# A change to a kernel

A Trainium2 kernel in raw Bass. Each change is traced through the code before it is run; then its result is given, and at the end why.

## The inputs

From the reference program:

~~~python
kernel_name = 'mk_perceiver_d1_seqx_r2_c8b27d'
~~~

The reference program's inputs, by name, type and shape:

~~~text
x: float32 [1, 512, 512]
ctx_1024: float32 [1, 8192, 512]
fside_BxSxS2_0: float32 [1, 512, 8192]
L0_xattn_Wq: float32 [512, 512]
L0_xattn_bq: float32 [512]
L0_xattn_Wk: float32 [512, 512]
L0_xattn_bk: float32 [512]
L0_xattn_Wv: float32 [512, 512]
L0_xattn_bv: float32 [512]
L0_xattn_beta_risk: float32 []
L0_xattn_beta_prio: float32 []
L0_xattn_beta_impl: float32 []
L0_attn_W_qkv: float32 [1536, 512]
L0_attn_b_qkv: float32 [1536]
L0_ffn_gate_w: float32 [8, 512]
L0_ffn_experts_gate_up: float32 [8, 1408, 512]
L0_ffn_experts_down: float32 [8, 512, 704]
L0_ffn_shared_gate_w: float32 [1408, 512]
L0_ffn_shared_up_w: float32 [1408, 512]
L0_ffn_shared_down_w: float32 [512, 1408]
L0_ffn_shared_expert_gate_w: float32 [1, 512]
~~~

## The kernel

This version passes the check below. Parts that the changes do not touch are left out, as marked.

~~~python
import itertools
from contextlib import ExitStack
import concourse.bass as bass
from concourse import mybir
F32 = mybir.dt.float32
F32R = mybir.dt.float32r
ALU = mybir.AluOpType
ACT = mybir.ActivationFunctionType
AX_X = mybir.AxisListType.X
P = 128
D = 512
S = 512
T = 8192
KC = D // P
ST = S // P
CT = T // P
U = 4
E = 8
NI = 704
SH = 11
LEAD = 8
CH = 3
WIDE = (256, 256, 192)
HALF = NI - 5 * P
MORE = 7
NU = E + MORE
RAW = 6
EPS = 1e-5
SCALE = float(D) ** -0.5
NEG = -1.0e30
HL = 3
LATE = 4 * KC
LATE_FROM = 16
EARLY = 48
KEY = 6
GROUP = 4
AHEAD = 2
WARM = 8
WARM3 = (1, 3)
R2 = 4
DOWN = tuple(reversed(range(ST)))
# ... lines 42 to 47 stand in the diff
    with ExitStack() as scope:
        KB = 1024
        base = 16512
        def at(name, shape, dt, kb):
            return nc.alloc_sbuf_tensor_at(name, shape, dt, offset=base + int(kb * KB))
        def sem(name):
            return scope.enter_context(nc.semaphore(name))
        x = at("x", [P, ST, D], F32, 0)
        ident = at("ident", [P, P], F32, 8)
        ones = at("ones", [P, P], F32, 8.5)
        causal = at("causal", [P, P], F32, 9)
        lower = at("lower", [P, E * E], F32, 9.5)
        gate = at("gate", [P, KC, E + 1], F32, 9.75)
        cols = at("cols", [P, 20], F32, 10)
        stats = at("stats", [P, ST, 6], F32, 10.125)
        eps = at("eps", [P, 1], F32, 10.21875)
        mv = at("mv", [P, ST, 2], F32, 10.25)
        std = at("std", [P, ST], F32, 10.3125)
        rstd = at("rstd", [P, ST], F32, 10.34375)
        beta = at("beta", [P, 1], F32, 10.375)
        mcol = at("mcol", [P, ST], F32, 10.40625)
        nbias = at("nbias", [P, ST], F32, 10.4375)
        rowsum = at("rowsum", [P, ST], F32, 10.46875)
        rinv = at("rinv", [P, ST], F32, 10.5)
        betas = at("betas", [P, 3], F32, 10.53125)
        lg = at("lg", [P, ST, E + 1], F32, 10.5625)
# ... lines 74 to 80 stand in the diff
        first_row = at("first_row", [P, E], F32, 11.84375)
        extra_row = at("extra_row", [P, E], F32, 11.875)
        home_s = at("home_s", [P, 1], mybir.dt.int32, 11.90625)
        gate_col = at("gate_col", [P, ST], F32, 10.90625)
        mcol_hi = at("mcol_hi", [P, ST], F32R, 10.9375)
        mcol_lo = at("mcol_lo", [P, ST], F32R, 10.96875)
        qk_hi = at("qk_hi", [P, KC, S], F32R, 12)
        qk_lo = at("qk_lo", [P, KC, S], F32R, 20)
        runmax = at("runmax", [P, S], F32, 28)
        ident_r = at("ident_r", [P, P], F32R, 204)
        shift_b = at("shift_b", [P, S], F32, 28)
        shift_a = at("shift_a", [P, S], F32, 30)
        ring1 = at("ring1", [P, U, 2, D], F32, 32)
        ring2 = at("ring2", [P, R2, 2, D], F32, 48)
        c_hi = at("c_hi", [P, 2, D], F32R, 68)
        c_lo = at("c_lo", [P, 2, D], F32R, 72)
        d_hi = [at(f"d_hi{s}", [P, 2, D], F32R, kb) for s, kb in enumerate((64, 12))]
        d_lo = [at(f"d_lo{s}", [P, 2, D], F32R, kb) for s, kb in enumerate((20, 24))]
        p32 = [at(f"p32{s}", [P, 2, S], F32, kb) for s, kb in enumerate((32, 40))]
        p_hi = [at(f"p_hi{s}", [P, 2, S], F32R, kb) for s, kb in enumerate((36, 44))]
        p_lo = [at(f"p_lo{s}", [P, 2, S], F32R, kb) for s, kb in enumerate((16, 68))]
        expsum = at("expsum", [P, 2, S], F32, 72)
        att = at("att", [P, CT, S], F32, 76)
        factor = at("factor", [P, S], F32, 204)
        wq_hi = at("wq_hi", [P, KC, D], F32R, 76)
        wq_lo = at("wq_lo", [P, KC, D], F32R, 84)
        wk_hi = at("wk_hi", [P, KC, D], F32R, 92)
        wk_lo = at("wk_lo", [P, KC, D], F32R, 100)
# ... lines 109 to 131 left out
        late_l = at("late_l", [P, LATE, D], F32R, 140)
        ln = at("ln", [P, ST, D], F32, 174)
        lnT_hi = at("lnT_hi", [P, KC, S], F32R, 182)
        lnT_lo = at("lnT_lo", [P, KC, S], F32R, 64)
        cT_hi = at("cT_hi", [P, KC, S], F32R, 190)
        cT_lo = at("cT_lo", [P, KC, S], F32R, 56)
        aq_hi = at("aq_hi", [P, KC, S], F32R, 12)
        aq_lo = at("aq_lo", [P, KC, S], F32R, 56)
        ak_hi = at("ak_hi", [P, KC, S], F32R, 20)
        ak_lo = at("ak_lo", [P, KC, S], F32R, 190)
        v32 = at("v32", [P, 2, D], F32, 28)
        v_hi = at("v_hi", [P, ST, D], F32R, 32)
        v_lo = at("v_lo", [P, ST, D], F32R, 48)
        probs = at("probs", [P, ST, S], F32, 40)
        pT_hi = at("pT_hi", [P, ST, S], F32R, 64)
        pT_lo = at("pT_lo", [P, ST, S], F32R, 144)
        bqkv_b = at("bqkv_b", [P, D], F32, 198)
        w_hi = [at(f"w_hi{s}", [P, 3, D], F32R, kb) for s, kb in enumerate((160, 24, 36))]
        w_lo = [at(f"w_lo{s}", [P, 3, D], F32R, kb) for s, kb in enumerate((166, 30, 42))]
        h_hi = at("h_hi", [P, 2, S], F32R, 48)
        h_lo = at("h_lo", [P, 2, S], F32R, 52)
        gated = at("gated", [P, 2, S], F32, 56)
        hid32 = at("hid32", [P, 2, S], F32, 60)
        raw = at("raw", [P, RAW, 3, D], F32, 72)
        raw_u = [at(f"raw_u{c}", [P, KC, 2 * WIDE[c]], F32, kb) for c, kb in enumerate((108, 116, 124))]
        raw_d = [at(f"raw_d{c}", [P, 2, D], F32, kb) for c, kb in enumerate((130, 134, 138))]
        wu_hi = [at(f"wu_hi{c}", [P, KC, 2 * WIDE[c]], F32R, kb) for c, kb in enumerate((142, 64, 102))]
        wu_lo = [at(f"wu_lo{c}", [P, KC, 2 * WIDE[c]], F32R, kb) for c, kb in enumerate((198, 72, 84))]
# ... lines 160 to 166 stand in the diff
        xg_lo = at("xg_lo", [P, KC, P], F32R, 80)
        l_hi = at("l_hi", [P, KC, S], F32R, 182)
        l_lo = at("l_lo", [P, KC, S], F32R, 190)
        gated_e = at("gated_e", [P, CH, 2 * P], F32, 56)
        hid_e = at("hid_e", [P, CH, 2 * P], F32, 60)
        hh_e = at("hh_e", [P, CH, 2 * P], F32R, 48)
        hl_e = at("hl_e", [P, CH, 2 * P], F32R, 52)
        cmp_gt = at("cmp_gt", [P, ST, E * E], F32, 64)
        cmp_ge = at("cmp_ge", [P, ST, E * E], F32, 65)
        slot_row = at("slot_row", [P, P], F32, 68)
        chosen = at("chosen", [P, 2, ST, E], F32, 68.5)
        carried = at("carried", [P, 2, ST, E], F32, 68.75)
        in_extra = at("in_extra", [P, ST, E], F32, 69)
        row_by = at("row_by", [P, ST, E], F32, 69.125)
        which_e = at("which_e", [P, MORE, E], F32, 69.25)
        hot = at("hot", [P, MORE, CH, E], F32, 69.5)
        token_col = at("token_col", [P, ST], F32, 71)
        counts = at("counts", [P, (ST + 1) * E], F32, 151)
        over = at("over", [P, CH, E], F32, 151.1875)
        extra_of = at("extra_of", [P, E], F32, 151.28125)
        extra_from = at("extra_from", [P, E], F32, 151.3125)
        rank_of = at("rank_of", [P, CH, E], F32, 151.34375)
        hot_e = at("hot_e", [P, MORE, E], F32, 151.4375)
        which32 = at("which32", [P, MORE], F32, 151.65625)
        which = at("which", [P, MORE], mybir.dt.int32, 151.6875)
        last_expert = at("last_expert", [P, 1], mybir.dt.int32, 11.625)
        last32 = at("last32", [P, 1], F32, 11.65625)
# ... lines 194 to 201 stand in the diff
        ones16 = at("ones16", [P, P], mybir.dt.bfloat16, 204.25)
        taken16 = at("taken16", [P, ST, E], mybir.dt.bfloat16, 204.5)
        nmr = at("nmr", [P, ST], F32, 204.75)
        blank = at("blank", [P, D // 2], F32, 206)
        ones_r = at("ones_r", [P, P], F32R, 207)
        slots = nc.dram_tensor("slots", (NU * P, ROW), F32, kind="Internal").ap()
        home = nc.dram_tensor("home", (2 * S + 1, D), F32, kind="Internal").ap()
        key_bias_row = nc.dram_tensor("key_bias_row", (1, D), F32, kind="Internal").ap()
        ps = scope.enter_context(nc.psum_tensor("ps", [P, 8, 512], F32))
        def turned_hidden(c):
            return ps[:, 3 + c, 0:2 * P]
        def gate_bank(n):
            return (n + (n >= LEAD)) % 2
        end_bank = (gate_bank(SH - 2), 2 + gate_bank(SH - 2))
        key_loaded = sem("key_loaded")
        weights_loaded = [sem(f"weights_loaded{k}") for k in range(KC)]
        wv_loaded, wqkv_loaded, bqkv_loaded, out_stored = sem("wv_loaded"), sem("wqkv_loaded"), sem("bqkv_loaded"), sem("out_stored")
        x_loaded = [sem(f"x_loaded{st}") for st in range(ST)]
        ring1_full = [sem(f"ring1_full{s}") for s in range(U)]
        ring2_full = [sem(f"ring2_full{s}") for s in range(R2)]
        raw_full = [sem(f"raw_full{s}") for s in range(RAW)]
        pool_step, dve_step = sem("pool_step"), sem("dve_step")
        consts_ready = sem("consts_ready")
        var_ready, std_ready, ln_ready = sem("var_ready"), sem("std_ready"), sem("ln_ready")
        lnT_psum, lnT_ready = sem("lnT_psum"), sem("lnT_ready")
        wqhi_ready, wqlo_ready, wkhi_ready, wklo_ready = sem("wqhi_ready"), sem("wqlo_ready"), sem("wkhi_ready"), sem("wklo_ready")
        lnT_lo_ready, m_psum, mhi_ready, mlo_ready = sem("lnT_lo_ready"), sem("m_psum"), sem("mhi_ready"), sem("mlo_ready")
        bias_terms, bias_parts = sem("bias_terms"), sem("bias_parts")
        query_first_loaded, query_rest_loaded = sem("query_first_loaded"), sem("query_rest_loaded")
        bv_added = sem("bv_added")
        qk_psum, qk_ready = sem("qk_psum"), sem("qk_ready")
        late_hi, late_lo, cT_lo_ready = sem("late_hi"), sem("late_lo"), sem("cT_lo_ready")
        delta_ready, factor_ready = sem("delta_ready"), sem("factor_ready")
        grouped, rescaled, resummed = sem("grouped"), sem("rescaled"), sem("resummed")
        qkhi_ready, late_small = sem("qkhi_ready"), sem("late_small")
        hi1_ready, lo1_ready, s_psum = sem("hi1_ready"), sem("lo1_ready"), sem("s_psum")
        att_ready, max_done = sem("att_ready"), sem("max_done")
        maxT_psum, diag_ready, maxb_psum, shift_ready = sem("maxT_psum"), sem("diag_ready"), sem("maxb_psum"), sem("shift_ready")
        shifted, exp_done, p_hi_ready, p_lo_ready, summed = sem("shifted"), sem("exp_done"), sem("p_hi_ready"), sem("p_lo_ready"), sem("summed")
        hi2_ready, lo2_ready, pv_done = sem("hi2_ready"), sem("lo2_ready"), sem("pv_done")
        sum_psum, cT_even, cT_odd, o_psum = sem("sum_psum"), sem("cT_even"), sem("cT_odd"), sem("o_psum")
        sum_read = sem("sum_read")
        qkv_psum, qk2_ready, v_ready = sem("qkv_psum"), sem("qk2_ready"), sem("v_ready")
        qk2_lo_ready, v_hi_ready, v_lo_ready, pT_lo_ready = sem("qk2_lo_ready"), sem("v_hi_ready"), sem("v_lo_ready"), sem("pT_lo_ready")
        scale_ready, logitT_psum, lgT_ready = sem("scale_ready"), sem("logitT_psum"), sem("lgT_ready")
        sc_psum, nbias_ready, probs_ready, pT_psum, pT_ready, y_psum = sem("sc_psum"), sem("nbias_ready"), sem("probs_ready"), sem("pT_psum"), sem("pT_ready"), sem("y_psum")
        logit_psum, logit_ready, gexp_ready = sem("logit_psum"), sem("logit_ready"), sem("gexp_ready")
# ... lines 249 to 255 stand in the diff
        dn_last_ready = sem("dn_last_ready")
        y_ready, y_stored = sem("y_ready"), sem("y_stored")
        met_loaded = [sem(f"met_loaded{st}") for st in range(ST)]
        turned_psum, xg_hi_ready, xg_lo_ready = sem("turned_psum"), sem("xg_hi_ready"), sem("xg_lo_ready")
        home_ready = sem("home_ready")
        up_psum, silu_e_done, prod_e_done, hT_psum, hh_ready, hl_ready = sem("up_psum"), sem("silu_e_done"), sem("prod_e_done"), sem("hT_psum"), sem("hh_ready"), sem("hl_ready")
        y_psum_e, out_psum, added, met_added = sem("y_psum_e"), sem("out_psum"), sem("added"), sem("met_added")
        down_hi_ready, down_lo_ready = sem("down_hi_ready"), sem("down_lo_ready")
        whi_ready, wlo_ready, g_psum, u_psum = sem("whi_ready"), sem("wlo_ready"), sem("g_psum"), sem("u_psum")
        silu_done, prod_done, h_ready, down_done = sem("silu_done"), sem("prod_done"), sem("h_ready"), sem("down_done")
        def query_high_count(k):
            return k + 2 if k < 2 else 2 * k + 1
        key_half = (slice(0, D // 2), slice(D // 2, D))
        block = scope.enter_context(nc.Block())
        @block.sync
        def _(sp):
            def load_x(st):
                sp.dma_start(x[:, st, :], x_in[st * P:(st + 1) * P, :]).then_inc(x_loaded[st], 16)
            def load_wq(k):
                sp.dma_start(wq[:, k, :], wq_in[:, k, :]).then_inc(weights_loaded[k], 16)
            def load_wk(k):
                sp.dma_start(wk[:, k, :], wk_in[:, k, :]).then_inc(weights_loaded[k], 16)
            sp.dma_start(wk[:, 0, key_half[0]], wk_in[:, 0, key_half[0]]).then_inc(weights_loaded[0], 16)
            sp.dma_start(wq[:, 0, 0:P], wq_in[:, 0, 0:P]).then_inc(query_first_loaded, 16)
            load_wq(1)
            load_x(0)
            load_wq(2)
# ... lines 283 to 297 left out
            def refill1(first, last):
                with sp.Fori(first, last) as g:
# ... lines 300 to 302 left out
                    sp.dma_start(slots[bass.ds(g * P - P, P), :].rearrange("p (h c) -> p h c", h=3),
                                 blank[:, 0:ROW // 3].unsqueeze(1).to_broadcast([P, 3, ROW // 3])).then_inc(cleared, 16)
            assert NU == CT // U - 1
# ... lines 306 to 315 left out
            refill1(4, 8)
            for s in range(R2):
                sp.dma_start(ring2[:, s, :, :], ctx_in[s]).then_inc(ring2_full[s], 16)
                refill1(8 + 2 * s, 10 + 2 * s)
            def refill2(first, last):
                with sp.Fori(first, last) as g:
                    for s in range(R2):
                        sp.wait_ge(lo2_ready, g * R2 + (s - R2 + 1))
                        sp.dma_start(ring2[:, s, :, :], ctx_in[g * R2 + s]).then_inc(ring2_full[s], 16)
            refill2(1, 4)
            sp.wait_ge(exp_done, 6)
            sp.dma_start(late[:, 0:3 * KC, :], wqkv_in.rearrange("p k (j c) -> p (k j) c", c=D)).then_inc(wqkv_loaded, 16)
            sp.wait_ge(exp_done, 8)
            sp.dma_start(late[:, 3 * KC:LATE, :], wv_in).then_inc(wv_loaded, 16)
            refill2(4, CT // 2 // R2)
            sp.wait_ge(late_lo, LATE)
            sp.wait_ge(sum_psum, 1)
            for n in range(RAW):
                sp.dma_start(raw[:, n, :, :], shared_in[n]).then_inc(raw_full[n], 16)
            def load_up(u, expert_, c, first=False):
                if not first:
                    sp.wait_ge(up_lo_ready, u * CH + (c + 1 - CH))
                sp.dma_start(raw_u[c][:, :, :], up_in[expert_ * 2 + c] if c < 2 else up_last_in[expert_]).then_inc(up_full[c], 16)
            def load_down(u, expert_, c, first=False):
                if not first:
                    if c < 2:
                        sp.wait_ge(dn_lo_ready, u * 2 + (c + 1 - 2))
# ... lines 343 to 362 stand in the diff
            sp.wait_ge(qkv_psum, ST + 2 * KC)
            for c in range(CH):
                load_up(0, 0, c, first=True)
            for c in range(CH):
                load_down(0, 0, c, first=True)
            for n in range(RAW, SH):
# ... lines 369 to 378 stand in the diff
                with sp.If(extra > m):
                    before_ = E - 1 if m == 0 else sp.value_load(which[0:1, m - 1:m], min_val=0, max_val=E - 1)
                    load_unit(E + m, sp.value_load(which[0:1, m:m + 1], min_val=0, max_val=E - 1), before_)
            load_down(extra + (E - 1), sp.value_load(last_expert[0:1, 0:1], min_val=0, max_val=E - 1), 2)
            sp.wait_ge(y_stored, (extra + E) * 16)
            for st in range(ST):
                for c in range(2):
                    first_ = 1 + c * S + st * P
                    sp.dma_start(met[:, c, st, :], home[first_:first_ + P, :]).then_inc(met_loaded[st], 16)
            for st in range(0, ST, 2):
                sp.wait_ge(added, ST + st + 1)
                sp.dma_start(out[st * P:(st + 1) * P, :], x[:, st, :]).then_inc(out_stored, 16)
            sp.wait_ge(added, ST + 5)
            sp.dma_start(out[3 * P:S, D // 2:D], x[:, 3, D // 2:D]).then_inc(out_stored, 16)
            sp.wait_ge(out_stored, 16 * (ST + 1))
        @block.gpsimd
        def _(pool):
            steps = [0]
            def step(ins):
                steps[0] += 1
                ins.then_inc(pool_step, 1)
                pool.wait_ge(pool_step, steps[0])
            step(pool.memset(eps[:, :], EPS))
            step(pool.memset(ident[:, :], 0.0))
            step(pool.affine_select(out=ident[:, :], in_=ident[:, :], compare_op=ALU.not_equal, fill=1.0,
                                    base=0, pattern=[[-1, P]], channel_multiplier=1))
            pool.sem_inc(consts_ready, 1)
# ... lines 406 to 415 left out
            pool.tensor_tensor(ident_r[:, :], ident[:, :], ident[:, :], ALU.mult).then_inc(consts_ready, 1)
# ... lines 417 to 435 left out
            with pool.Fori(1, CT // U) as g:
# ... lines 437 to 446 left out
            pool.wait_ge(y_psum, ST)
            pool.iota(slot_row[:, :], pattern=[[1, P]], base=0, channel_multiplier=0,
                      allow_small_or_imprecise_dtypes=True).then_inc(iota_ready, 1)
            pool.iota(token_col[:, :], pattern=[[P, ST]], base=1, channel_multiplier=1,
                      allow_small_or_imprecise_dtypes=True).then_inc(iota_ready, 1)
            def scatter_rows(c, first, last):
                for st in range(first, last):
                    pool.indirect_dma_start(slots, bass.IndirectOffsetOnAxis(row_of[:, c, st:st + 1], 0),
                                            rows_n[:, st, :], None).then_inc(rows_out, 16)
            def down_last_low(u, last=False):
                pool.wait_ge(dn_hi_ready, u * CH + CH)
                if not last:
                    pool.wait_ge(up_lo_ready, u * CH + (CH + 1))
                pool.tensor_tensor(wd_lo[2][:, :, :], raw_d[2][:, :, :], wd_hi[2][:, :, :].bitcast(F32),
                                   ALU.subtract).then_inc(dn_last_ready, 1)
            for n in range(1, LEAD + 1):
                if n == 2:
                    pool.wait_ge(h_ready, 1)
                low_parts(n, n % RAW, n % HL)
                if n == 4:
                    pool.wait_ge(cleared, 16 * NU)
                    pool.wait_ge(rows_ready, 1)
                    scatter_rows(0, 0, 3)
                if n == 5:
                    scatter_rows(0, 3, ST)
                if n == 6:
                    pool.wait_ge(rows_out, 16 * ST)
# ... lines 474 to 503 stand in the diff
            low_parts(LEAD + 1, (LEAD + 1) % RAW, (LEAD + 1) % HL)
            send_home(final)
            low_parts(SH - 1, (SH - 1) % RAW, (SH - 1) % HL)
        @block.scalar
        def _(act):
            act.dma_start(wk[:, 0, key_half[1]], wk_in[:, 0, key_half[1]]).then_inc(weights_loaded[0], 16)
            act.dma_start(wq[:, 0, P:D], wq_in[:, 0, P:D]).then_inc(query_rest_loaded, 16)
            for k in range(1, 3):
                act.dma_start(wk[:, k, :], wk_in[:, k, :]).then_inc(weights_loaded[k], 16)
            def root(n, i, st):
                act.wait_ge(var_ready, (n - 1) * ST + i + 1)
                act.activation(std[:, st:st + 1], mv[:, st, 1:2], ACT.Sqrt, bias=eps[:, :]).then_inc(std_ready, 1)
            def evacuate_lnT(n, i, st, to, bank):
                cut = slice(st * P, (st + 1) * P)
                act.wait_ge(lnT_psum, (n - 1) * ST + i + 1)
                turned = ps[:, bank + st, :].rearrange("p (k c) -> p k c", k=KC)
                act.activation(to[:, :, cut], turned, ACT.Copy).then_inc(lnT_ready, 1)
            def wq_high(k):
                act.wait_ge(weights_loaded[k], 32)
                act.activation(wq_hi[:, k, :], wq[:, k, :], ACT.Copy).then_inc(wqhi_ready, 1)
            def normal(n, i, st):
                act.wait_ge(scale_ready, (n - 1) * ST + i + 1 - (2 if n > 1 else 0) - (1 if n == 3 and i >= 2 else 0))
                to = ln_a[:, st, :] if n == 1 else ln[:, st, :] if n == 2 else rows_n[:, st, 0:D]
                act.activation(to, x[:, st, :], ACT.Identity, scale=rstd[:, st:st + 1],
                               bias=nmr[:, st:st + 1]).then_inc(ln_ready, 1)
            def wk_high(k):
                act.wait_ge(weights_loaded[k], 32)
# ... lines 531 to 535 left out
            act.activation(any_root[:, :], ident[:, 0:1], ACT.Sqrt)
# ... lines 537 to 574 left out
            with act.Fori(1, EARLY // U) as g:
                for s in range(U):
                    ctx_high(g, s)
            def probabilities(g, s):
                act.wait_ge(summed, g * R2 + (s + 1))
                act.wait_ge(shifted, g * R2 + (s + 1))
                act.activation(p32[s % 2][:, :, :], att[:, bass.ds((g * R2 + s) * 2, 2), :], ACT.Exp).then_inc(exp_done, 1)
# ... lines 582 to 626 left out
            with act.Fori(2, LATE_FROM // R2) as g:
# ... lines 628 to 631 left out
            with act.Fori(LATE_FROM // R2, CT // 2 // R2) as g:
# ... lines 633 to 663 left out
            def shared_sides_high(n):
                slot, w = n % RAW, n % HL
                act.wait_ge(down_done, n + (1 - HL + CREDIT))
# ... lines 667 to 671 left out
            def silu(n):
                act.wait_ge(g_psum, n + 1)
                act.wait_ge(prod_done, n + (1 - 2 + CREDIT))
                act.activation(gated[:, n % 2, :], ps[:, gate_bank(n), :], ACT.Silu).then_inc(silu_done, 1)
# ... lines 676 to 692 left out
            def gathered_high(u, bank=6):
                act.wait_ge(turned_psum, u + 1)
                act.activation(xg_hi[:, :, :].rearrange("p k c -> p (k c)"), ps[:, bank, :],
                               ACT.Copy).then_inc(xg_hi_ready, 1)
            def unit(u, first=False, second=False, last=False):
                silu_e(u, 0)
                down_high(u, 1)
                if not first:
                    keep(u - 1, first=second)
                if not last:
                    up_high(u + 1, 0)
                else:
                    shared_sides_high(LEAD + 1)
                    shared_down_high(LEAD + 1)
                silu_e(u, 1)
                hidden_high(u, 0)
                if not first:
                    act.wait_ge(y_psum_e, u * CH)
                down_high(u, 2)
                silu_e(u, 2)
                hidden_high(u, 1)
                if not last:
                    gathered_high(u + 1)
                    up_high(u + 1, 1)
                    hidden_high(u, 2)
                    up_high(u + 1, 2)
                    act.wait_ge(y_psum_e, u * CH + 1)
                    down_high(u + 1, 0)
                else:
                    hidden_high(u, 2)
            shared_sides_high(0)
            shared_down_high(0)
            for n, i in enumerate(DOWN):
# ... lines 726 to 728 left out
            act.activation(std[:, 0:1], ident[:, 0:1], ACT.Sqrt)
# ... lines 730 to 749 left out
            for n in range(LEAD):
                silu(n)
                if n + 2 <= LEAD:
                    shared_sides_high(n + 2)
                    shared_down_high(n + 2)
                if n == LEAD - 4:
                    up_high(0, 0)
                if n == LEAD - 3:
                    act.wait_ge(more_ready, 1)
                    up_high(0, 1)
                if n == LEAD - 2:
                    act.wait_ge(down_lo_ready, RAW)
                    up_high(0, 2)
            act.wait_ge(rows_out, 16 * 2 * ST)
            down_high(0, 0)
            gathered_high(0, bank=gate_bank(LEAD - 2))
            unit(0, first=True)
            unit(1, second=True)
            final = act.value_load(more[0:1, 0:1], min_val=0, max_val=MORE) + (E - 1)
            with act.Fori(2, final) as e:
                unit(e)
            unit(final, last=True)
            shared_sides_high(SH - 1)
            shared_down_high(SH - 1)
            silu(LEAD)
            keep(final)
            for n in range(LEAD + 1, SH):
# ... lines 777 to 782 left out
        def _(pe):
            pe.sem_inc(s_psum, 2)
            pe.sem_inc(pv_done, 2)
            pe.sem_inc(down_done, CREDIT)
            def turn_ln(n, i, st, src, bank):
                pe.wait_ge(ln_ready, (n - 1) * ST + i + 1)
                for k in range(KC):
                    mm = pe.transpose(ps[:, bank + st, k * P:(k + 1) * P], src[:, st, k * P:(k + 1) * P],
                                      ident[:, :])
# ... lines 792 to 906 left out
            def turn_maximum(tiles, bank):
                pe.wait_ge(max_done, tiles + 1)
                for q in range(ST):
                    mm = pe.transpose(ps[:, bank, q * P:(q + 1) * P], runmax[:, q * P:(q + 1) * P], ident[:, :])
# ... lines 911 to 927 left out
            with pe.Fori(1, EARLY // U) as g:
# ... lines 929 to 965 left out
            with pe.Fori(2, CT // 2 // R2 - 1) as g:
# ... lines 967 to 970 left out
            def sum_columns():
                pe.wait_ge(resummed, 2)
                for st in range(ST):
                    mm = pe.transpose(ps[:, 3, st * P:(st + 1) * P], expsum[:, 0, st * P:(st + 1) * P], ident[:, :])
# ... lines 975 to 1021 left out
            def turn_probs(n, i):
                pe.wait_ge(probs_ready, n + 1)
                for k in range(i + 1):
                    mm = pe.transpose(ps[:, i, k * P:(k + 1) * P], probs[:, i, k * P:(k + 1) * P], ident[:, :])
                mm.then_inc(pT_psum, 1)
            for n, i in enumerate(DOWN):
# ... lines 1028 to 1042 left out
            for n, i in enumerate(DOWN):
# ... lines 1044 to 1083 left out
            def turn_logits():
                pe.wait_ge(lgT_ready, 1)
                for st in range(ST):
                    mm = pe.transpose(ps[:, 7, 32 * st:32 * st + 2 * (E + 1)], lgT[0:2 * (E + 1), st * P:(st + 1) * P],
                                      ident[0:2 * (E + 1), 0:2 * (E + 1)])
                mm.then_inc(logit_psum, 1)
            def wait_split(n):
                pe.wait_ge(whi_ready, n + 1)
                pe.wait_ge(wlo_ready, n + 1)
                pe.wait_ge(prod_done, n + (1 - 2 + CREDIT))
# ... lines 1094 to 1096 left out
            def up_shared(n, kept=None):
                wait_split(n)
                side_shared(n, 0, gate_bank(n), g_psum)
                if kept is not None:
                    pe.wait_ge(y_ready, kept + 1)
                side_shared(n, 1, 2 + gate_bank(n), u_psum)
            def down_shared(n):
# ... lines 1104 to 1106 left out
                for st in range(ST if n < SH - 1 else ST - 1):
                    hi, lo = (h[:, n % 2, st * P:(st + 1) * P] for h in (h_hi, h_lo))
                    for a, b in ((hi, w_hi), (hi, w_lo), (lo, w_hi)):
                        mm = pe.matmul(ps[:, 4 + st, :], a, b[n % HL][:, 2, :],
                                       start=(n in (0, LEAD) and a is hi and b is w_hi), stop=False, skip_group_check=True)
                    if n == SH - 1:
                        mm.then_inc(out_psum, 1)
                if n < SH - 1:
                    mm.then_inc(down_done, 1)
            def down_end():
                p, w = (SH - 1) % 2, (SH - 1) % HL
                hi, lo = (h[:, p, (ST - 1) * P:S] for h in (h_hi, h_lo))
                for half, bank in enumerate(end_bank):
                    c = slice(half * D // 2, (half + 1) * D // 2)
                    for i, (a, b) in enumerate(((hi, w_hi), (hi, w_lo), (lo, w_hi))):
                        mm = pe.matmul(ps[:, bank, 0:D // 2], a, b[w][:, 2, c], start=(i == 0), stop=(i == 2))
                    mm.then_inc(out_psum, 1)
            def up(u, c):
                pe.wait_ge(xg_lo_ready, u + 1)
                pe.wait_ge(up_lo_ready, u * CH + (c + 1))
                out_ = ps[:, c % 2, 0:2 * WIDE[c]]
                for k in range(KC):
                    pe.matmul(out_, xg_hi[:, k, :], wu_hi[c][:, k, :], start=(k == 0), stop=False)
                    pe.matmul(out_, xg_hi[:, k, :], wu_lo[c][:, k, :], start=False, stop=False)
                    mm = pe.matmul(out_, xg_lo[:, k, :], wu_hi[c][:, k, :], start=False, stop=(k == KC - 1))
                mm.then_inc(up_psum, 1)
            def turn_hidden(u, c):
                pe.wait_ge(prod_e_done, u * CH + (c + 1))
                for t in range(2):
                    mm = pe.transpose(turned_hidden(c)[:, t * P:(t + 1) * P], hid_e[:, c, t * P:(t + 1) * P],
                                      ident[:, :])
                mm.then_inc(hT_psum, 1)
            def down(u, c):
                pe.wait_ge(hl_ready, u * CH + (c + 1))
                if c < 2:
                    pe.wait_ge(dn_lo_ready, u * 2 + (c + 1))
                else:
                    pe.wait_ge(dn_last_ready, u + 1)
                for t in range(2 if c < 2 else 1):
                    hi, lo = (h[:, c, t * P:(t + 1) * P] for h in (hh_e, hl_e))
                    for i, (a, b) in enumerate(((hi, wd_hi), (hi, wd_lo), (lo, wd_hi))):
                        mm = pe.matmul(ps[:, 2, :], a, b[c][:, t, :], start=(c == 0 and t == 0 and i == 0), stop=False)
                if c == 2:
# ... lines 1150 to 1161 stand in the diff
                if not first:
                    down(u - 1, 2)
# ... lines 1164 to 1170 stand in the diff
                turn_hidden(u, 0)
                up(u, 2)
                turn_hidden(u, 1)
                if not first:
                    pe.wait_ge(y_ready, u)
                down(u, 0)
                turn_hidden(u, 2)
                down(u, 1)
            def count_places():
                pe.wait_ge(taken_ready, 1)
                for st in range(ST):
                    for q in range(st + 1):
                        pe.matmul(ps[:, 5, st * E:(st + 1) * E], before[:, :] if q == st else ones16[:, :],
                                  taken16[:, q, :], start=(q == 0), stop=(q == st))
                for q in range(ST):
                    mm = pe.matmul(ps[:, 5, ST * E:(ST + 1) * E], ones16[:, :], taken16[:, q, :],
                                   start=(q == 0), stop=(q == ST - 1))
                mm.then_inc(place_psum, 1)
            side_ended(0, 0, 0, g_psum)
            turn_logits()
            side_ended(0, 1, 2, u_psum)
            side_ended(1, 0, 1, g_psum)
            count_places()
            side_ended(1, 1, 3, u_psum)
            pe.wait_ge(counts_read, 1)
            for n in range(LEAD):
                if 1 <= n < LEAD - 1:
# ... lines 1198 to 1209 stand in the diff
            side_shared(LEAD, 0, gate_bank(LEAD), g_psum)
            down(final, 2)
            side_shared(LEAD, 1, 2 + gate_bank(LEAD), u_psum)
            for n in range(LEAD, SH):
                if n < SH - 1:
                    up_shared(n + 1, kept=final if n == LEAD else None)
                down_shared(n)
            down_end()
        @block.vector
        def _(dve):
            steps = [0]
            def step(ins):
                steps[0] += 1
                ins.then_inc(dve_step, 1)
                dve.wait_ge(dve_step, steps[0])
            def moments(st):
                step(dve.bn_stats(stats[:, st, :], x[:, st, :]))
                dve.bn_aggr(mv[:, st, :], stats[:, st, :]).then_inc(var_ready, 1)
            step(dve.memset(ones[:, :], 1.0))
            dve.sem_inc(att_ready, SB)
            dve.sem_inc(summed, 2)
            dve.sem_inc(prod_done, CREDIT)
            def low_lnT(n, i, st, hi, lo, bank):
                cut = slice(st * P, (st + 1) * P)
                dve.wait_ge(lnT_ready, (n - 1) * ST + i + 1)
                turned = ps[:, bank + st, :].rearrange("p (k c) -> p k c", k=KC)
                dve.tensor_tensor(lo[:, :, cut], turned, hi[:, :, cut].bitcast(F32),
                                  ALU.subtract).then_inc(lnT_lo_ready, 1)
# ... lines 1238 to 1322 left out
            def diagonal(to, of):
                return dve.tensor_tensor(to[:, :, :], ident[:, :].unsqueeze(1).to_broadcast([P, ST, P]),
# ... lines 1325 to 1330 left out
            def shift_pair(rows, by):
                dve.tensor_tensor(rows, rows, by[:, :].unsqueeze(1).to_broadcast([P, 2, S]),
# ... lines 1333 to 1357 left out
            with dve.Fori(2, KEY) as g:
# ... lines 1359 to 1365 left out
            with dve.Fori(KEY + 1, EARLY // U) as g:
# ... lines 1367 to 1422 left out
            with dve.Fori(2, LATE_FROM // R2) as g:
                for s in range(R2):
                    lows(g, s)
                    shift_pair(att[:, bass.ds((g * R2 + (s + AHEAD)) * 2, 2), :], shift_b)
            with dve.Fori(LATE_FROM // R2, CT // 2 // R2 - 1) as g:
                for s in range(R2):
                    lows(g, s)
                    shift_pair(att[:, bass.ds((g * R2 + (s + AHEAD)) * 2, 2), :], shift_b)
# ... lines 1431 to 1501 left out
            for n, i in enumerate(DOWN):
# ... lines 1503 to 1555 left out
            def hidden(n):
                p = n % 2
                up_ = ps[:, 2 + gate_bank(n), :]
                dve.wait_ge(silu_done, n + 1)
                dve.wait_ge(u_psum, n + 1)
                dve.wait_ge(down_done, n + (1 - 2 + CREDIT))
                h = hid32[:, p, :]
                dve.tensor_tensor(h, gated[:, p, :], up_, ALU.mult).then_inc(prod_done, 1)
                dve.wait_ge(prod_done, n + (1 + CREDIT))
# ... lines 1565 to 1574 left out
            def extra_units():
# ... lines 1576 to 1580 left out
                step(dve.tensor_reduce(most[:, :], extra_of[:, :], AX_X, ALU.add))
# ... lines 1582 to 1585 left out
            def further_units():
                dve.tensor_copy(more[:, :], most[:, :])
# ... lines 1588 to 1598 left out
                dve.tensor_scalar(no_more[:, :], most[:, :], 0.0, float(E - 1), ALU.is_equal, ALU.mult)
                step(dve.tensor_scalar(last_m[:, :], most[:, :], 1.0, None, ALU.subtract))
# ... lines 1601 to 1630 left out
            def up_low_half(u, c, second):
                k = slice(KC // 2, KC) if second else slice(0, KC // 2)
                if not second:
                    dve.wait_ge(up_hi_ready, u * CH + (c + 1))
                ins = dve.tensor_tensor(wu_lo[c][:, k, :], raw_u[c][:, k, :], wu_hi[c][:, k, :].bitcast(F32), ALU.subtract)
                if second:
# ... lines 1637 to 1673 left out
            def unit(u, first=False, last=False):
                if first:
                    dve.wait_ge(down_done, LEAD + CREDIT)
                    for st in (2, 0, 1, 3):
                        add_shared(st)
                product_e(u, 0)
                down_low(u, 1)
                if not last:
                    up_low_half(u + 1, 0, False)
                product_e(u, 1)
                hidden_low(u, 0)
                if not last:
                    up_low_half(u + 1, 0, True)
                product_e(u, 2)
                hidden_low(u, 1)
                if not last:
                    gathered_low(u + 1)
                    up_low_half(u + 1, 1, False)
                    hidden_low(u, 2)
                    up_low_half(u + 1, 1, True)
                    up_low(u + 1, 2)
                    down_low(u + 1, 0)
                else:
                    hidden_low(u, 2)
            for n in range(LEAD):
# ... lines 1699 to 1710 left out
                if n == LEAD - 3:
                    up_low(0, 0)
                if n == LEAD - 2:
                    dve.wait_ge(down_lo_ready, 8)
                    up_low(0, 1)
            gathered_low(0, bank=gate_bank(LEAD - 2))
            dve.wait_ge(down_lo_ready, LEAD + 1)
            up_low(0, 2)
            down_low(0, 0)
            unit(0, first=True)
            final = dve.value_load(more[0:1, 0:1], min_val=0, max_val=MORE) + (E - 1)
            with dve.Fori(1, final) as e:
                unit(e)
            unit(final, last=True)
            hidden(LEAD)
            hidden(LEAD + 1)
# ... lines 1727 to 1730 left out
            dve.wait_ge(down_done, SH - 1 + CREDIT)
# ... lines 1732 to 1736 left out
            for half, bank in enumerate(end_bank):
# ... lines 1738 to 1741 left out
def kernel(x, ctx_1024, fside_BxSxS2_0, L0_xattn_Wq, L0_xattn_bq, L0_xattn_Wk, L0_xattn_bk, L0_xattn_Wv, L0_xattn_bv,
# ... lines 1743 to 1748 left out
    def rows(w):
# ... lines 1750 to 1769 left out
    given = {
# ... lines 1771 to 1773 left out
        "wq_in": rows(L0_xattn_Wq),
        "wk_in": rows(L0_xattn_Wk),
        "wq_t_in": np.asarray(L0_xattn_Wq).T.reshape(P, KC, D),
        "wk_t_in": rows(np.asarray(L0_xattn_Wk).T),
        "bq_in": np.asarray(L0_xattn_bq).reshape(1, D),
        "bk_in": np.asarray(L0_xattn_bk).reshape(1, D),
        "wv_in": rows(np.asarray(L0_xattn_Wv).T),
        "wqkv_in": rows(np.asarray(L0_attn_W_qkv).T),
        "gate_in": rows(np.concatenate([np.asarray(L0_ffn_gate_w), np.asarray(L0_ffn_shared_expert_gate_w)]).T),
# ... lines 1783 to 1801 left out
~~~

## The check

Each version is built for the chip and then run in the instruction-level simulator with its race detector on. The run must end, and the outputs must be finite and agree with the reference within bounds. A version can fail by a data race, a semaphore race, a deadlock, NaN or inf, wrong values, a read of memory that it has not written, or a refusal by the build. The simulator fills memory that was never written with NaN and refuses most reads of bytes that still belong to an earlier tile.

## Change 1, to the kernel above

~~~diff
--- before.py
+++ after.py
@@ -42,6 +42,7 @@
 SB = 4
 CREDIT = 3
 ROW = D + 16
+AHEAD_ROWS = E - 1
 def perceiver_layer(nc, x_in, stream1, ctx_in, wq_in, wk_in, wq_t_in, wk_t_in, bq_in, bk_in, wv_in, wqkv_in, gate_in, shared_in, up_in,
                     up_last_in, down_in,
                     cols_in, bv_in, bqkv_in, betas_in, out):
@@ -74,7 +75,7 @@
         ex = at("ex", [P, ST, E + 1], F32, 10.75)
         wn = at("wn", [P, ST, E], F32, 11)
         rank = at("rank", [P, ST, E], F32, 11.25)
-        home_all = at("home_all", [P, NU], F32, 11.5)
+        home_all = at("home_all", [P, NU, 2], F32, 11.5)
         row32 = at("row32", [P, 2, ST], F32, 11.75)
         row_of = at("row_of", [P, 2, ST], mybir.dt.int32, 11.78125)
         weight_of = at("weight_of", [P, 2, ST], F32, 11.8125)
@@ -160,7 +161,8 @@
         wd_hi = [at(f"wd_hi{c}", [P, 2, D], F32R, kb) for c, kb in enumerate((152, 156, 16))]
         wd_lo = [at(f"wd_lo{c}", [P, 2, D], F32R, kb) for c, kb in enumerate((176, 12, 20))]
         rows_n = at("rows_n", [P, ST, ROW], F32, 151.75)
-        xgn = at("xgn", [P, D + 1], F32, 172)
+        xgn = at("xgn", [P, D], F32, 170)
+        first_rows = [at(f"first_rows{u}", [P, D], F32, kb) for u, kb in enumerate((172, 174, 160, 162, 164, 166, 168))]
         y_out = at("y_out", [P, D], F32, 82)
         met = at("met", [P, 2, ST, D], F32, 108)
         xg_hi = at("xg_hi", [P, KC, P], F32R, 180)
@@ -194,8 +196,8 @@
         last_m = at("last_m", [P, 1], F32, 11.6875)
         no_more = at("no_more", [P, 1], F32, 11.71875)
         last_hot = at("last_hot", [P, MORE], F32, 69.46875)
-        most = at("most", [P, 1], F32, 11.5625)
-        more = at("more", [P, 1], mybir.dt.int32, 11.59375)
+        most = at("most", [P, 1], F32, 11.96875)
+        more = at("more", [P, 1], mybir.dt.int32, 11.9375)
         gate_parts = at("gate_parts", [P, KC, 2 * (E + 1)], F32R, 200)
         lgT = at("lgT", [P, S], F32, 202)
         before = at("before", [P, P], mybir.dt.bfloat16, 204)
@@ -249,7 +251,8 @@
         taken_ready, place_psum, counts_read = sem("taken_ready"), sem("place_psum"), sem("counts_read")
         iota_ready, more_ready = sem("iota_ready"), sem("more_ready")
         cleared, rows_ready, xg_full = sem("cleared"), sem("rows_ready"), sem("xg_full")
-        rows_out, second_homes, home_kept = sem("rows_out"), sem("second_homes"), sem("home_kept")
+        first_full = [sem(f"first_full{u}") for u in range(3)]
+        rows_out, second_homes, home_full = sem("rows_out"), sem("second_homes"), sem("home_full")
         up_full = [sem(f"up_full{c}") for c in range(CH)]
         dn_full = [sem(f"dn_full{c}") for c in range(CH)]
         up_hi_ready, up_lo_ready, dn_hi_ready, dn_lo_ready = sem("up_hi_ready"), sem("up_lo_ready"), sem("dn_hi_ready"), sem("dn_lo_ready")
@@ -343,20 +346,22 @@
                     else:
                         sp.wait_ge(dn_last_ready, u)
                 sp.dma_start(raw_d[c][:, :, :], down_in[expert_ * CH + c]).then_inc(dn_full[c], 16)
-            def load_rows(u, first=False):
-                if not first:
-                    sp.wait_ge(home_kept, u)
-                    sp.wait_ge(turned_psum, u)
-                sp.dma_start(xgn[:, :], slots[bass.ds(u * P, P), 0:D + 1]).then_inc(xg_full, 16)
-            def load_unit(u, expert_, expert_before, second=False):
-                if not second:
+            def load_rows(u):
+                sp.wait_ge(turned_psum, u)
+                sp.dma_start(xgn[:, :], slots[bass.ds(u * P, P), 0:D]).then_inc(xg_full, 16)
+            def load_first_rows(u):
+                sp.dma_start(first_rows[u][:, :], slots[u * P:(u + 1) * P, 0:D]).then_inc(first_full[min(u, 2)], 16)
+            def load_unit(u, expert_, expert_before, second=False, rows=True):
+                if rows:
                     load_rows(u)
                 load_up(u, expert_, 0)
                 if not second:
                     load_down(u - 1, expert_before, 2)
                 load_up(u, expert_, 1)
                 if second:
-                    load_rows(u)
+                    sp.wait_ge(down_done, LEAD - 1 + CREDIT)
+                    for early in range(2, AHEAD_ROWS):
+                        load_first_rows(early)
                 load_up(u, expert_, 2)
                 load_down(u, expert_, 0)
                 load_down(u, expert_, 1)
@@ -369,10 +374,13 @@
                 sp.wait_ge(down_lo_ready, n - RAW + 1)
                 sp.dma_start(raw[:, n % RAW, :, :], shared_in[n]).then_inc(raw_full[n % RAW], 16)
             sp.wait_ge(rows_out, 16 * 2 * ST)
-            load_rows(0, first=True)
-            load_unit(1, 1, 0, second=True)
-            with sp.Fori(2, E) as e:
-                load_unit(e, e, e - 1)
+            load_first_rows(0)
+            load_first_rows(1)
+            sp.dma_start(home_all[:, :, :], slots.rearrange("(u p) c -> p u c", p=P)[:, :, D:D + 2]).then_inc(home_full, 16)
+            load_unit(1, 1, 0, second=True, rows=False)
+            with sp.Fori(2, AHEAD_ROWS) as e:
+                load_unit(e, e, e - 1, rows=False)
+            load_unit(E - 1, E - 1, E - 2)
             sp.wait_ge(more_ready, 1)
             extra = sp.value_load(more[0:1, 0:1], min_val=0, max_val=MORE)
             for m in range(MORE):
@@ -474,30 +482,23 @@
                     pool.tensor_scalar(rows_n[:, :, D], rows_n[:, :, D], float(S), None, ALU.add).then_inc(second_homes, 1)
                     pool.wait_ge(second_homes, 1)
                     scatter_rows(1, 0, ST)
-            def keep_home(u):
-                pool.wait_ge(xg_full, u * 16 + 16)
-                pool.tensor_copy(home_all[:, bass.ds(u, 1)], xgn[:, D:D + 1]).then_inc(home_kept, 1)
             def send_home(u, first=False):
                 if not first:
                     pool.wait_ge(y_stored, u * 16)
-                pool.wait_ge(home_kept, u + 1)
-                pool.tensor_copy(home_s[:, :], home_all[:, bass.ds(u, 1)]).then_inc(home_ready, 1)
+                pool.tensor_copy(home_s[:, :], home_all[:, bass.ds(u, 1), 0]).then_inc(home_ready, 1)
                 pool.wait_ge(y_ready, u + 1)
                 pool.wait_ge(home_ready, u + 1)
                 pool.tensor_tensor(blank[:, 0:1], blank[:, 0:1], blank[:, 1:2], ALU.add)
                 pool.indirect_dma_start(home, bass.IndirectOffsetOnAxis(home_s[:, :], 0),
                                         y_out[:, :], None).then_inc(y_stored, 16)
-            keep_home(0)
-            keep_home(1)
             down_last_low(0)
+            pool.wait_ge(home_full, 16)
             pool.wait_ge(more_ready, 1)
             final = pool.value_load(more[0:1, 0:1], min_val=0, max_val=MORE) + (E - 1)
             send_home(0, first=True)
-            keep_home(2)
             down_last_low(1)
             with pool.Fori(2, final) as e:
                 send_home(e - 1)
-                keep_home(e + 1)
                 down_last_low(e)
             send_home(final - 1)
             down_last_low(final, last=True)
@@ -1150,12 +1151,16 @@
                     pe.matmul(ps[:, 2, :], hh_e[:, 2, P:2 * P], wd_hi[2][:, 1, :], start=False, stop=False)
                     mm = pe.matmul(ps[:, 2, :], hh_e[:, 2, P:2 * P], wd_lo[2][:, 1, :], start=False, stop=True)
                 mm.then_inc(y_psum_e, 1)
-            def turn_gathered(u, bank=6):
-                pe.wait_ge(xg_full, u * 16 + 16)
+            def turn_gathered(u, bank=6, ahead=False):
+                if ahead:
+                    pe.wait_ge(first_full[min(u, 2)], 16 if u < 2 else 16 * (AHEAD_ROWS - 2))
+                else:
+                    pe.wait_ge(xg_full, u * 16 - 16 * (AHEAD_ROWS - 1))
+                rows = first_rows[u] if ahead else xgn
                 for k in range(KC):
-                    mm = pe.transpose(ps[:, bank, k * P:(k + 1) * P], xgn[:, k * P:(k + 1) * P], ident[:, :])
+                    mm = pe.transpose(ps[:, bank, k * P:(k + 1) * P], rows[:, k * P:(k + 1) * P], ident[:, :])
                 mm.then_inc(turned_psum, 1)
-            def unit(u, first=False, last=False):
+            def unit(u, first=False, last=False, ahead=False):
                 if not first:
                     pe.wait_ge(prod_e_done, u * CH)
                 up(u, 0)
@@ -1164,7 +1169,7 @@
                 if first:
                     pe.wait_ge(added, 1)
                 if not last:
-                    turn_gathered(u + 1)
+                    turn_gathered(u + 1, ahead=ahead)
                 if first:
                     pe.wait_ge(added, ST)
                 up(u, 1)
@@ -1198,12 +1203,14 @@
                     up_shared(n + 1)
                 if n == LEAD - 2:
                     pe.wait_ge(prod_done, LEAD - 1 + CREDIT)
-                    turn_gathered(0, bank=gate_bank(n))
+                    turn_gathered(0, bank=gate_bank(n), ahead=True)
                 down_shared(n)
-            unit(0, first=True)
+            unit(0, first=True, ahead=True)
+            for u in range(1, AHEAD_ROWS - 1):
+                unit(u, ahead=True)
             pe.wait_ge(more_ready, 1)
             final = pe.value_load(more[0:1, 0:1], min_val=0, max_val=MORE) + (E - 1)
-            with pe.Fori(1, final) as e:
+            with pe.Fori(AHEAD_ROWS - 1, final) as e:
                 unit(e)
             unit(final, last=True)
             wait_split(LEAD)
~~~

### Trace

1. The hunks in order.
 - `AHEAD_ROWS = E - 1` = 7.
 - `home_all` becomes `[P, NU, 2]` at 11.5.
 - `xgn` shrinks to `[P, D]` and moves from 172 to 170. Seven `first_rows` tiles go to 172, 174, 160, 162, 164, 166 and 168.
 - `most` moves to 11.96875 and `more` to 11.9375.
 - `home_kept` goes; `first_full[0..2]` and `home_full` arrive.
 - sync: `load_rows` loses one wait and its `first` form, `load_first_rows` is new, `load_unit` gains `rows`, a `down_done` wait stands before the loads of rows 2 to 6, one DMA fills `home_all`, and the Fori is split.
 - gpsimd: `keep_home` goes and `send_home` reads `home_all[..., 0]` after one `home_full` wait.
 - tensor: `turn_gathered` chooses its source and semaphore, units 1 to 5 are unrolled, and the Fori starts at 6.

2. Small-tile addresses. `home_all` is 15*2*4 = 120 bytes, 11.5 to 11.617 KiB, and `last_expert` starts at 11.625. The old `most` (11.5625) and `more` (11.59375) would now lie inside it; both were moved. `extra_row` ends at 11.90625 and `home_s` takes 4 bytes there. `more` and `most` take 4 bytes each at 11.9375 and 11.96875, and `qk_hi` starts at 12. No printed tile collides.

3. The row tiles are 2 KiB each. Rows 2 to 6 cover 160 to 170, `xgn` 170 to 172, row 0 172 to 174, row 1 174 to 176. `rows_n` is 4*528*4 = 8448 bytes from 151.75, ending exactly at 160. `wd_lo[0]` starts at 176. `ln` (174 to 182) held the second normalisation; its transposes feed work that precedes `rows_out`. The real overlap is shared slot 0: `w_hi[0]` 160 to 166 and `w_lo[0]` 166 to 172.

4. Can rows 2 to 6 overwrite shared weights still in use? Slot 0 serves n = 0, 3, 6, 9. The scalar loop prepares up to n = 8 before the units, so the last user before the loads is n = 6. `sp.wait_ge(down_done, LEAD - 1 + CREDIT)` waits for 10. The count begins at 3 and gains one per `down_shared`, so 10 means n = 0 to 6 have finished. The increment sits on the last matmul, and the Trainium skill (TensorE) says matmuls complete in program order. The up matmuls of n = 6 precede it in program order, and the low-part reads of n = 6 through `wait_split` and the `down_lo_ready` wait in `down_shared`. `load_rows(7)` follows on the same sequencer, so `xgn` is covered as well.

5. Can n = 9 overwrite rows that are still to be transposed? `shared_sides_high(LEAD + 1)` is in scalar's `unit(final, last=True)`. The previous scalar unit ran `gathered_high(final)`, which waits `turned_psum >= final + 1`; all rows 0..final have then been read. gpsimd's `low_parts(LEAD + 1)` comes after `send_home(final - 1)`, whose `y_ready` wait for `final` reaches past `down(final - 1, 2)`. That matmul is in tensor's unit `final`, issued after the transposes in unit `final - 1`. So neither 160..166 nor 166..172 is taken back early.

6. Semaphore counts for the transposes. Row 0 waits `first_full[0] >= 16`; row 1, in `unit(0)`, waits `first_full[1] >= 16`. `range(1, 6)` gives units 1 to 5, turning rows 2 to 6, each waiting `first_full[2] >= 16*5 = 80`. The loads `range(2, 7)` are five DMAs on that semaphore, 80 in total. The DMA page warns that intermediate counts of DMAs sharing a semaphore do not identify which landed; waiting for the whole total avoids that.

7. The late rows. The tensor Fori starts at e = 6 and turns row 7, waiting 7*16 - 96 = 16, the first `xg_full` load. Row 8 waits 32; row 14 waits 128, the eighth load. With `more` = 0, final = 7: the Fori makes one trip, turns row 7, and unit 7 is last. With `more` = 7, final = 14 and e runs 6 to 13. sync issues `load_rows(7)` always and `load_rows(8 + m)` only when `extra > m`, so the counts match.

8. Reuse of `xgn`: `load_rows(u)` waits `turned_psum >= u`. For u = 8 that means rows 0 to 7 have been turned, so row 7 has been read. gpsimd no longer reads `xgn`, so dropping the `home_kept` wait leaves no reader unguarded.

9. Does the new `down_done` wait form a cycle? sync first issues row 0, which tensor needs at n = 6 before `down_shared(6)`. sync then runs `load_up(1, 1, 0)` and `load_up(1, 1, 1)`, waiting `up_lo_ready` 1 and 2; vector gives these at n = 5 and n = 6 from unit 0 weights already requested. `down_shared(6)` needs shared weights whose loads were issued before `rows_out`, and hidden values; nothing from unit 1. No cycle shows. Later, `load_rows(7)` waits for row 6, turned in tensor's unit 5, whose weights were requested in earlier trips. The extra units follow the same pattern.

10. The sync Fori: e = 2 to 6 with `rows=False`, then `load_unit(7, 7, 6)`. The previous expert's third down chunk goes in each time, ending with `load_down(6, 6, 2)`. The sequence of up and down loads is the original 1 to 7, with nothing lost or doubled.

11. The `home_all` source. `slots` has NU*P = 1920 rows, cleared as 15 blocks, and all eight scatters are awaited by `rows_out >= 128`. Row u*P + p goes to partition p, column u. Columns 512 and 513 lie inside ROW = 528; column 513 is carried but never used. The destination has its partitions in dim 0 and `[15, 2]` along the row, which the DMA rules allow. The 1920 short runs over 16 engines are about 120 each, far below 65,535.

12. `send_home`: `home_all[:, bass.ds(u, 1), 0]` is `[P, 1]` with the unit index varying, matching `home_s`. The conversion to int32 on gpsimd in SBUF is as before. `pool.wait_ge(home_full, 16)` precedes every call, and `y_stored` protects `home_s` from being rewritten early. The old per-unit value and the new one come from the same slot row.

13. Did `keep_home` pace anything else? `down_last_low(u)` waits `dn_hi_ready` u*3 + 3. Scalar produces that third piece only after `y_psum_e >= u * CH`, so the previous unit's `wd_lo[2]` reads are over. The pacing was not needed there.

14. PSUM bank 6. In unit u, `up(u, 0)` waits `xg_lo_ready >= u + 1` before `turn_gathered(u + 1)`, so bank 6 has been drained by the low-part read. The `added` waits of unit 0 still stand before turn 1. Moving `more_ready` after unit 5 only delays a threshold wait; `final` is not used before it.

15. Forecast: no fault was found. The riskiest new access is the DMA of rows 2 to 6 over slot 0 of the shared weights. It is closed in front by `sp.wait_ge(down_done, LEAD - 1 + CREDIT)` and behind by the `turned_psum` wait in `gathered_high(final)`. Tiles in the left-out allocation lines and the builder's view of the 8-byte runs remain a small risk. The version should pass.

Verdict before the run: it passes the check (chance of passing: 87 in 100).

### Result

The version passed the check. It also gave the right result on a Trainium2 chip.

## Why change 1 passed

A near version failed with a semaphore race:

~~~text
SemaphoreRace: PE (I-4201) waits for semaphore $209 first_full >= 16, which can be met by SP (I-700) (incremented it to 16) and also by SP (I-701) (incremented it to 32): on hardware the wait may pass after either.
~~~

From that version to this one:

~~~diff
--- before.py
+++ after.py
@@ -252,5 +252,5 @@
         iota_ready, more_ready = sem("iota_ready"), sem("more_ready")
         cleared, rows_ready, xg_full = sem("cleared"), sem("rows_ready"), sem("xg_full")
-        first_full = sem("first_full")
+        first_full = [sem(f"first_full{u}") for u in range(3)]
         rows_out, second_homes, home_full = sem("rows_out"), sem("second_homes"), sem("home_full")
         up_full = [sem(f"up_full{c}") for c in range(CH)]
@@ -351,5 +351,5 @@
                 sp.dma_start(xgn[:, :], slots[bass.ds(u * P, P), 0:D]).then_inc(xg_full, 16)
             def load_first_rows(u):
-                sp.dma_start(first_rows[u][:, :], slots[u * P:(u + 1) * P, 0:D]).then_inc(first_full, 16)
+                sp.dma_start(first_rows[u][:, :], slots[u * P:(u + 1) * P, 0:D]).then_inc(first_full[min(u, 2)], 16)
             def load_unit(u, expert_, expert_before, second=False, rows=True):
                 if rows:
@@ -1154,5 +1154,5 @@
             def turn_gathered(u, bank=6, ahead=False):
                 if ahead:
-                    pe.wait_ge(first_full, u * 16 + 16)
+                    pe.wait_ge(first_full[min(u, 2)], 16 if u < 2 else 16 * (AHEAD_ROWS - 2))
                 else:
                     pe.wait_ge(xg_full, u * 16 - 16 * (AHEAD_ROWS - 1))
~~~

The easiest place to break was the arrival of the early rows. SP issues `load_first_rows(0)` and `load_first_rows(1)` back to back, with no wait between them, while PE needs row 0 first.

In the near version both loads increment one `first_full`, and PE waits `u * 16 + 16`. The message names this: PE's wait for 16 "can be met by SP (I-700)", which brings the semaphore to 16, "and also by SP (I-701)", which brings it to 32. The DMA page of the Trainium skill gives the same rule: completion is not FIFO per issuing engine, and with two DMAs in flight on one semaphore the later one's engine increments can fill the earlier one's count. PE could then transpose a partly landed row 0. The near version on a chip: not run.

Here `first_full[min(u, 2)]` gives rows 0 and 1 a semaphore each, waited at 16. Rows 2 to 6 share the third, but every wait on it asks for `16 * (AHEAD_ROWS - 2)` = 80, the total of its five loads, so no partial count is trusted. `xg_full` may be shared, since `sp.wait_ge(turned_psum, u)` keeps the next load back until the earlier row has been transposed.

Rows 2 to 6 over shared slot 0 are safe in front through `sp.wait_ge(down_done, LEAD - 1 + CREDIT)` and behind through the `turned_psum` wait in `gathered_high(final)`. The check and the chip run passed.

The trace in hindsight. Step 6 decided it: rows 0 and 1 each wait 16 on their own semaphore, and rows 2 to 6 wait 16*5 = 80, the whole total, with the DMA page's warning cited. Steps 7 and 8 close the `xg_full` reuse. Step 15 ranks the slot 0 overlap as riskiest, whereas the near run broke at the semaphores of step 6; the overlap's closing lines recount correctly (3 + 7 = 10).

Step 14 is false in one clause: only `pe.wait_ge(added, 1)` stands before turn 1, while `pe.wait_ge(added, ST)` comes after it, before `up(u, 1)`. Its conclusion holds, since vector's first `add_shared` is for `st` 2, whose sums lie in bank 4 + 2 = 6.

Step 3 on `ln`, and parts of steps 4, 5 and 9, rest on left-out lines. The result settles step 15's doubts about unseen tiles and the 8-byte runs for the input tested; larger `more` values may be not run.

To carry over. When loads that used to be paced one by one are issued ahead together, check each wait on a semaphore they share: each load that it does not count must be ordered after the wait or after the loads that it counts; otherwise it must ask for the total of all loads in flight on it, or each load needs its own semaphore.
